# A change to a kernel

A Trainium2 kernel in raw Bass. Each change is traced through the code before it is run; then its result is given, and at the end why.

## The inputs

From the reference program:

~~~python
kernel_name = 'mk_decoder_preln_d2_seqx_r8_c6e62e'
~~~

The reference program's inputs, by name, type and shape:

~~~text
x: float32 [32, 128, 128]
ctx_1024: float32 [32, 128, 128]
L0_attn_w_q: float32 [128, 128]
L0_attn_w_k: float32 [128, 128]
L0_attn_w_v: float32 [128, 128]
L0_attn_w_o: float32 [128, 128]
L0_attn_rel_bias_table: float32 [32, 16]
L0_xattn_Wq: float32 [1024, 128]
L0_xattn_bq: float32 [1024]
L0_xattn_Wk: float32 [1024, 128]
L0_xattn_bk: float32 [1024]
L0_xattn_Wv: float32 [1024, 128]
L0_xattn_bv: float32 [1024]
L0_xattn_Wo: float32 [128, 1024]
L0_xattn_bo: float32 [128]
L0_ffn_Wg: float32 [128, 8]
L0_ffn_bg: float32 [8]
L0_ffn_W1: float32 [8, 128, 512]
L0_ffn_b1: float32 [8, 512]
L0_ffn_W2: float32 [8, 512, 128]
L0_ffn_b2: float32 [8, 128]
L0_ffn_gamma: float32 [128]
L0_ffn_beta: float32 [128]
L1_attn_w_q: float32 [1024, 128]
L1_attn_w_kv: float32 [128, 128]
L1_attn_w_out: float32 [128, 1024]
L1_attn_ln_g: float32 [128]
L1_attn_ln_b: float32 [128]
L1_attn_lno_g: float32 [128]
L1_attn_lno_b: float32 [128]
L1_xattn_Wq: float32 [128, 128]
L1_xattn_bq: float32 [128]
L1_xattn_Wk: float32 [128, 128]
L1_xattn_bk: float32 [128]
L1_xattn_Wv: float32 [128, 128]
L1_xattn_bv: float32 [128]
L1_xattn_Wo: float32 [128, 128]
L1_xattn_bo: float32 [128]
L1_ffn_expert_sel: float32 [64, 128]
L1_ffn_keys: float32 [64, 128, 128]
L1_ffn_values: float32 [64, 128, 128]
~~~

## The kernel

This version passes the check below. Parts that the changes do not touch are left out, as marked.

~~~python
from collections import namedtuple
from contextlib import ExitStack, contextmanager
import numpy as np
import concourse.bass as bass
from concourse import mybir
# ... lines 6 to 11 stand in the diff
ACT = mybir.ActivationFunctionType
AX_X = mybir.AxisListType.X
P = 128
NSEQ = 32
H = 16
DH = P // H
HG = 4
NG = H // HG
REP = 4
VW = 32
HID = 1024
HC = HID // P
EPS = 1e-5
# ... lines 25 to 28 left out
        self.sem = [nc.alloc_semaphore(f"{phase_name}_{name}_{s}") for s in range(slots)]
        self.per_turn, self.credit = per_turn, credit
    def at(self, turn, item=0):
        return turn * self.per_turn + (item + 1 + self.credit)
@contextmanager
def phase(nc):
    before = nc.snapshot_sems()
# ... lines 36 to 47 left out
def open_stages(eng, *opened):
    for stage in opened:
        for s in stage.sem:
            eng.sem_inc(s, stage.credit)
class Steps:
    def __init__(self, eng, sem, turn=0, per_turn=0):
        self.eng, self.sem, self.turn, self.per_turn, self.n, self.base = eng, sem, turn, per_turn, 0, 0
# ... lines 55 to 58 left out
    def after(self, n=None):
# ... lines 60 to 75 left out
        at = first = max([0] + [end[f] for f in follows])
# ... lines 77 to 99 left out
def run(eng, order, turns, stages, steps=None, per_turn=0):
    def call(name, s, i, group):
        stages[name](s, i) if group is None else stages[name](s, i, group)
    for name, s, late, group in order:
        if not late:
            call(name, s, 0, group)
    with eng.Fori(1, turns) as i:
        if steps:
            steps.enter(i - 1, per_turn)
        for name, s, late, group in order:
            call(name, s, i - 1 if late else i, group)
    if steps:
        steps.leave(turns - 1)
    for name, s, late, group in order:
        if late:
            call(name, s, turns - 1, group)
def norm_stats(dve, steps, gate, x, stat, mom, done):
    steps.mark(dve.bn_stats(stat, x))
    steps.after()
    dve.sem_inc(gate, 1)
    steps.mark(dve.bn_aggr(mom, stat))
    steps.after()
    dve.tensor_scalar(mom[:, 1:2], mom[:, 1:2], EPS, None, ALU.add).then_inc(done, 1)
# ... lines 123 to 125 left out
def layer0_attention(nc, a, xres, scratch):
    SL = 4
    TURNS = NSEQ // SL
    PERIOD = 14.5
    LATENCY = 0.3
    with phase(nc) as ctx:
        def sb(name, shape, dt=F32):
            return ctx.enter_context(nc.sbuf_tensor(name, shape, dt))
        def sem(name):
            return nc.alloc_semaphore(name)
# ... lines 136 to 153 left out
        rstd = sb("rstd", [P, SL])
        xn, xt = sb("xn", [P, SL, P]), sb("xt", [P, SL, P])
# ... lines 156 to 158 left out
        nmx, eh = sb("nmx", [P, SL, H]), sb("eh", [P, SL, H * P])
        pt = sb("pt", [P, SL, H * P])
        rcp = sb("rcp", [P, SL, H])
        ao, aot = sb("ao", [P, SL, P]), sb("aot", [P, SL, P])
# ... lines 163 to 170 left out
        consts, consts_g, act_consts = sem("consts"), sem("consts_g"), sem("act_consts")
        vsteps, vgate, tgate = sem("vsteps"), sem("vgate"), sem("tgate")
        ctx_in = Stage(nc, "a0", "ctx_in", SL)
        t = stages(nc, "a0", SL, (
            "var", "rstd", "xn", "xt_ps", "xt", "v_ps", "v", "qk",
            "o_ps", "o", "ot_ps", "ao", "aot_ps", "aot", "x1_ps", "x1",
            "c_ps", "c", "g_ps", "g", "s_ps", "vo_ps", "e", "vo", "x2_ps", "colmax"), ("sh_ps", "nmx", "eh", "pt_ps", "pt"), ("qk_ps", "high"))
        def normed(n, before):
            return [("dve", ("norm", n), 0.75, before), ("pool", ("power", n), 0.5, [("dve", ("norm", n))]),
                    ("dve", ("centre", n), 0.3, [("pool", ("power", n))]),
                    ("pe", ("turn", n), 0.25, [("dve", ("centre", n))]),
                    ("act", ("turned", n), 0.2, [("pe", ("turn", n))])]
        order = timetable(
# ... lines 184 to 189 left out
            [task for g in range(NG) for task in (
                ("pe", ("scores", g), 0.7, [("dve", "split")] if g == 0 else [("act", "value")] if g == 1 else
                 [("act", ("exps", g - 2))]),
                ("dve", ("row_max", g), 0.65, [("pe", ("scores", g))]),
                ("act", ("exps", g), 1.1, [("dve", ("row_max", g))]))] +
            [task for g in range(NG) for task in (
                ("pe", ("turn_weights", g), 0.5,
                 [("act", ("exps", g)), ("act", ("exps", g + 2) if g < 2 else ("weights", g - 2))]),
                ("act", ("weights", g), 0.5, [("pe", ("turn_weights", g))]))] +
            [("pe", ("weigh", g), 0.45, [("act", ("weights", NG - 1))]) for g in range(NG)] +
            [("act", "heads", 0.5, [("pe", ("weigh", g)) for g in range(NG)]),
             ("pe", "turn_heads", 0.5, [("act", "heads")]),
             ("dve", "divide", 0.55, [("pe", "turn_heads")]),
             ("pe", "turn_out", 0.25, [("dve", "divide")]),
# ... lines 204 to 219 left out
        def _(sp):
# ... lines 221 to 239 left out
            open_stages(sp, ctx_in)
            with sp.Fori(0, TURNS) as i:
# ... lines 242 to 245 left out
        def _(pool):
            pool.memset(neghalf[:, :], -0.5).then_inc(consts_g, 1)
            pool.memset(ones[:, :], 1.0).then_inc(consts_g, 1)
            pool.memset(va[:, :, :, DH + 1:VW], 0.0).then_inc(consts_g, 1)
            pool.memset(va[:, :, :, DH:DH + 1], 1.0).then_inc(consts_g, 1)
            pool.wait_ge(consts_g, 4)
            open_stages(pool, t.rstd)
            def power(s, i, n):
                pool.wait_ge(t.var.sem[s], i * 2 + (n + 2))
                pool.tensor_tensor(rstd[:, s:s + 1], mom[:, s, 1:2], neghalf[:, :],
                                   ALU.pow).then_inc(t.rstd.sem[s], 1)
            run(pool, order["pool"], TURNS, {"power": power})
        @block.vector
        def _(dve):
            open_stages(dve, t.var, t.xn, t.qk, t.nmx, t.colmax, t.ao, t.vo, t.x1)
            dve.wait_ge(w_in, 16 * 18)
            dve.tensor_scalar(wq[:, :], wq[:, :], DH ** -0.5, None, ALU.mult).then_inc(consts, 1)
# ... lines 263 to 268 left out
            sc = 64 ** -0.5
            dve.wait_ge(fold_ps, 1)
            dve.wait_ge(consts_g, 4)
            dve.tensor_scalar(wqk[:, :], bank[1][0][:, 0:P], sc, None, ALU.mult).then_inc(fold_ready, 1)
            dve.tensor_scalar(ucol[:, :], bank[1][0][:, P:P + 1], sc, None, ALU.mult).then_inc(fold_ready, 1)
            dve.tensor_scalar(wr[:, :], ones[:, :], bank[1][0][:, P + 1:P + 2], sc, ALU.mult,
                              ALU.mult).then_inc(fold_ready, 1)
            dve.tensor_scalar(crow[:, :], ones[0:1, :], bank[1][1][0:1, P:P + 1], sc, ALU.mult,
                              ALU.mult).then_inc(fold_ready, 1)
# ... lines 278 to 281 left out
            def norm(s, i, n):
                if n:
                    dve.wait_ge(t.x1.sem[s], t.x1.at(i))
                dve.sem_inc(vgate, 1)
                steps.mark(dve.bn_stats(stat[:, s, :], xres[:, i * SL + s, :]))
                steps.after()
                dve.sem_inc(vgate, 1)
                steps.mark(dve.bn_aggr(mom[:, s, :], stat[:, s, :]))
                steps.after()
                dve.tensor_scalar(mom[:, s, 1:2], mom[:, s, 1:2], EPS, None,
                                  ALU.add).then_inc(t.var.sem[s], 1)
            def centre(s, i, n):
                dve.wait_ge(t.rstd.sem[s], i * 2 + (n + 2))
                dve.sem_inc(vgate, 1)
                dve.tensor_scalar(xn[:, s, :], xres[:, i * SL + s, :], mom[:, s, 0:1], rstd[:, s:s + 1],
                                  ALU.subtract, ALU.mult).then_inc(t.xn.sem[s], 1)
            def split(s, i):
                dve.wait_ge(t.high.sem[s], t.high.at(i, 0))
                dve.scalar_tensor_tensor(qs[:, s, :], qh[:, s, :], lowq[:, 0:1], bank[s][1][:, :],
                                         ALU.mult, ALU.add)
                dve.wait_ge(t.high.sem[s], t.high.at(i, 1))
                dve.scalar_tensor_tensor(ks[:, s, :], kh[:, s, :], lowk[:, 0:1], bank[s][0][:, :],
                                         ALU.mult, ALU.add).then_inc(t.qk.sem[s], 1)
            def row_max(s, i, g):
                dve.wait_ge(t.sh_ps.sem[s], t.sh_ps.at(i, g))
                dve.tensor_reduce(nmx[:, s, g * HG:(g + 1) * HG],
                                  bank[s][g % 2][:, :].rearrange("p (h k) -> p h k", h=HG),
                                  AX_X, ALU.max, negate=True).then_inc(t.nmx.sem[s], 1)
            def divide(s, i):
# ... lines 311 to 314 left out
                dve.tensor_tensor(ao[:, s, :].rearrange("p (h d) -> p h d", h=H), o[:, :, 0:DH],
                                  rcp[:, s, :].unsqueeze(2).to_broadcast([P, H, DH]),
                                  ALU.mult).then_inc(t.ao.sem[s], 1)
            def add1(s, i):
                dve.wait_ge(t.x1_ps.sem[s], t.x1_ps.at(i))
                dve.sem_inc(vgate, 1)
                dve.tensor_tensor(xres[:, i * SL + s, :], xres[:, i * SL + s, :], bank[s][1][:, 0:P],
                                  ALU.add).then_inc(t.x1.sem[s], 1)
            def col_max(s, i):
                dve.wait_ge(t.s_ps.sem[s], t.s_ps.at(i))
                dve.tensor_reduce(nmax[:, s:s + 1], bank[s][0][:, 0:P], AX_X, ALU.max,
                                  negate=True).then_inc(t.colmax.sem[s], 1)
            def scale_v(s, i):
# ... lines 328 to 331 left out
                dve.tensor_scalar(vo[:, s, :], bank[s][1][:, 0:P], einv[:, s:s + 1], None,
                                  ALU.mult).then_inc(t.vo.sem[s], 1)
            def add2(s, i):
                dve.wait_ge(t.x2_ps.sem[s], t.x2_ps.at(i))
                dve.sem_inc(vgate, 1)
                dve.tensor_tensor(xres[:, i * SL + s, :], xres[:, i * SL + s, :], bank[s][0][:, 0:P], ALU.add)
            run(dve, order["dve"], TURNS, {
                "norm": norm, "centre": centre, "split": split, "row_max": row_max,
                "divide": divide, "add1": add1, "col_max": col_max, "scale_v": scale_v, "add2": add2}, steps, SL * 6)
        @block.scalar
        def _(act):
            open_stages(act, t.xt, t.high, t.v, t.eh, t.pt, t.o, t.aot, t.c, t.g, t.e)
            act.wait_ge(consts_g, 4)
# ... lines 345 to 357 left out
            def exps(s, i, g):
                act.wait_ge(t.nmx.sem[s], t.nmx.at(i, g))
                for h in range(g * HG, (g + 1) * HG):
                    m = act.activation(eh[:, s, h * P:(h + 1) * P], bank[s][g % 2][:, h % HG * P:(h % HG + 1) * P],
                                       ACT.Exp, bias=nmx[:, s, h:h + 1])
# ... lines 363 to 383 left out
            run(act, order["act"], TURNS, {
                "turned": turned, "high": high, "value": value, "exps": exps, "weights": weights,
                "heads": heads, "out_turned": out_turned, "ctx_turned": ctx_turned, "keys": keys, "exp_cols": exp_cols})
        @block.tensor
        def _(pe):
            open_stages(pe, t.xt_ps, t.qk_ps, t.v_ps, t.sh_ps, t.pt_ps, t.o_ps, t.ot_ps, t.aot_ps,
# ... lines 390 to 409 left out
            pe.wait_ge(consts_g, 4)
            pe.wait_ge(bias_in, 32)
            def turn(s, i, n):
                pe.wait_ge(t.xn.sem[s], i * 2 + (n + 2))
                pe.transpose(bank[s][0][:, 0:P], xn[:, s, :], ident[:, :]).then_inc(t.xt_ps.sem[s], 1)
# ... lines 415 to 425 left out
            def scores(s, i, g):
                if g == 1:
                    pe.wait_ge(t.v.sem[s], t.v.at(i))
                    pe.sem_inc(tgate, 1)
                if g >= 2:
                    pe.wait_ge(t.eh.sem[s], t.eh.at(i, g - 2))
                    pe.sem_inc(tgate, 1)
# ... lines 433 to 465 left out
            def turn_out(s, i):
                pe.wait_ge(t.ao.sem[s], t.ao.at(i))
                pe.transpose(bank[s][0][:, 0:P], ao[:, s, :], ident[:, :]).then_inc(t.aot_ps.sem[s], 1)
# ... lines 469 to 499 left out
def normed_and_turned(nc, ctx, name, xres, xall, number_of_experts):
    TG = 4
    GROUPS = NSEQ // TG
    RING = 4
    PER_BANK = 512 // number_of_experts
    NL = -(-NSEQ // PER_BANK)
    def sb(n, shape, dt=F32):
        return ctx.enter_context(nc.sbuf_tensor(f"{name}_{n}", shape, dt))
    def sem(n):
        return nc.alloc_semaphore(f"{name}_{n}")
    ident, neghalf = sb("ident", [P, P]), sb("neghalf", [P, NSEQ])
    stat, mom, rstd = sb("stat", [P, NSEQ, 6]), sb("mom", [P, NSEQ, 2]), sb("rstd", [P, NSEQ])
    xn, xt = sb("xn", [P, NSEQ, P]), sb("xt", [P, NSEQ, P])
    turned = [ctx.enter_context(nc.psum_tensor(f"{name}_turned{b}", [P, 512], F32)) for b in range(RING)]
    logits = [ctx.enter_context(nc.psum_tensor(f"{name}_logits{b}", [P, 512], F32)) for b in range(NL)]
    w_in, pow_ready, stats_done, aggr_done, var_ready, rstd_ready, xn_ready = (
        sem("w_in"), sem("neghalf_ready"), sem("stats_done"), sem("aggr_done"), sem("var"), sem("rstd_ready"),
# ... lines 517 to 523 left out
    def pool_part(pool):
# ... lines 525 to 527 left out
        pool.tensor_tensor(rstd[:, :], mom[:, :, 1], neghalf[:, :], ALU.pow).then_inc(rstd_ready, 1)
    def dve_part(dve):
# ... lines 530 to 537 left out
        dve.tensor_scalar(mom[:, :, 1], mom[:, :, 1], EPS, None, ALU.add).then_inc(var_ready, 1)
# ... lines 539 to 576 left out
def layer0_routing(nc, a, xres, xall, acc, weight, xs):
    E, TG = 8, 4
    with phase(nc) as ctx:
        def sb(name, shape, dt=F32):
            return ctx.enter_context(nc.sbuf_tensor(f"r0_{name}", shape, dt))
        def sem(name):
            return nc.alloc_semaphore(f"r0_{name}")
# ... lines 584 to 587 left out
        logit, top, idx = sb("logit", [P, NSEQ, E]), sb("top", [P, NSEQ, 8]), sb("idx", [P, NSEQ, 8], U32)
# ... lines 589 to 613 left out
        def _(dve):
# ... lines 615 to 624 left out
            dve.tensor_tensor(gap[:, :], top[:, :, 1], top[:, :, 0], ALU.subtract).then_inc(gap_ready, 1)
# ... lines 626 to 645 left out
            dve.tensor_tensor(weight[:, :, :], weight[:, :, :], second[:, :, :], ALU.add).then_inc(weight_ready, 1)
            for g in range(n.groups):
                dve.wait_ge(bias_ps, g + 1)
                dve.tensor_tensor(n.rows(acc, g), n.rows(n.xn, g), by_bias[g % 2][:, :], ALU.add).then_inc(acc_ready, 1)
# ... lines 650 to 684 left out
def experts(nc, ctx_name, w1_dram, w2_dram, b1_dram, weight, xall, acc, n_experts, chunks, func):
    SL = 2
    TG = 4
    GROUPS = NSEQ // TG
    UP, DOWN = 4, 4
    TURNS = n_experts // SL
    N = SL * GROUPS
    RING, LEAD = (8, 3) if chunks == 1 else (2, 1)
    by_pool = [chunks == 1 and g % 4 != 3 for g in range(N)]
    SPLIT_AT = 2
    with phase(nc) as ctx:
        def sb(name, shape, dt=F32):
            return ctx.enter_context(nc.sbuf_tensor(f"{ctx_name}_{name}", shape, dt))
        def sem(name):
            return nc.alloc_semaphore(f"{ctx_name}_{name}")
# ... lines 700 to 712 left out
        w_high, w_split, pgate = sem("w_high"), sem("w_split"), sem("pgate")
# ... lines 714 to 731 left out
        def _(sp):
            sp.sem_inc(added, N)
            with sp.Fori(0, TURNS) as i:
# ... lines 735 to 743 left out
        def _(pool):
            pool.sem_inc(w_split, SL)
            def split_weights(i, s):
                pool.wait_ge(w_in[s], i * 32 + 32)
                pool.wait_ge(added, i * N + (s + 1) * GROUPS)
                pool.sem_inc(pgate, 1)
# ... lines 750 to 765 left out
        def _(pe):
            pe.sem_inc(up_ps, UP)
            pe.sem_inc(down_ps, RING)
# ... lines 769 to 801 left out
        def _(act):
            act.sem_inc(hidden_ready, UP)
            with act.Fori(0, TURNS) as i:
# ... lines 805 to 819 left out
        def _(dve):
            dve.sem_inc(mine_ready, 1)
            def add(i, n):
# ... lines 823 to 828 left out
                for k in range(TG):
                    q = g * TG + k
                    m = dve.scalar_tensor_tensor(acc[:, q, :], down[n % DOWN][:, k * P:(k + 1) * P],
                                                 mine[:, s, q:q + 1], acc[:, q, :], ALU.mult, ALU.add)
                m.then_inc(added, 1)
            def step(i, n, last):
# ... lines 835 to 837 left out
                add(i, n)
# ... lines 839 to 842 left out
def layer1_self_attention(nc, a, xres, acc):
    SL = 4
    TURNS = NSEQ // SL
# ... lines 846 to 849 left out
    with phase(nc) as ctx:
        def sb(name, shape, dt=F32):
            return ctx.enter_context(nc.sbuf_tensor(f"s1_{name}", shape, dt))
        def sem(name):
            return nc.alloc_semaphore(f"s1_{name}")
# ... lines 855 to 862 left out
        stat, mom, rstd = sb("stat", [P, SL, 6]), sb("mom", [P, SL, 2]), sb("rstd", [P, SL])
        y, xn, xt = sb("y", [P, SL, P]), sb("xn", [P, SL, P]), sb("xt", [P, SL, P])
        qt, kt, va = sb("qt", [P, SL, HC, P]), sb("kt", [P, SL, P]), sb("va", [P, SL, D + 1])
        nmx, ex = sb("nmx", [P, SL, H]), sb("ex", [P, SL, H * P])
        pt, rcp = sb("pt", [P, SL, H * P]), sb("rcp", [P, SL, H])
        ao, aot = sb("ao", [P, SL, HID]), sb("aot", [P, SL, HC, P])
        bank = [[ctx.enter_context(nc.psum_tensor(f"s1_bank{s}{b}", [P, 512], F32)) for b in range(2)]
                for s in range(SL)]
        w_in, consts_g, consts, vsteps, vgate, tgate = (
            sem("w_in"), sem("consts_g"), sem("consts"), sem("vsteps"), sem("vgate"), sem("tgate"))
        t = stages(nc, "s1", SL, (
            "var", "rstd", "xn", "xt_ps", "xt", "qa_ps", "qb_ps", "qa", "qb", "kv_ps", "kv",
            "aot_ps", "aota", "aotb", "out_ps", "ffn_added", "x_normed"), ("s_ps", "nmx", "e", "pt_ps", "pt", "o_ps", "ao"))
        NLOADS = 11
        def normed(n, before, use, length):
            return [("dve", ("norm", n), 0.75, before), ("pool", ("power", n), 0.5, [("dve", ("norm", n))]),
                    ("dve", (use, n), length, [("pool", ("power", n))])]
        order = timetable(
# ... lines 881 to 889 left out
            [task for g in range(NG) for task in (
                ("pe", ("scores", g), 1.1, ([("act", "keys_values")] + [("dve", "queries_b")] if g < 2 else
                                            [("act", ("exps", g - 2))])),
                ("dve", ("row_max", g), 0.65, [("pe", ("scores", g))]),
                ("act", ("exps", g), 1.1, [("dve", ("row_max", g))]))] +
            [task for g in range(NG) for task in (
                ("pe", ("turn_weights", g), 0.5,
                 [("act", ("exps", g)), ("act", ("exps", g + 2) if g < 2 else ("weights", g - 2))]),
                ("act", ("weights", g), 0.5, [("pe", ("turn_weights", g))]))] +
            [task for g in range(NG) for task in (
                ("pe", ("weigh", g), 0.9, [("act", ("weights", g + 2))] if g < 2 else [("dve", ("divide", g - 2))]),
                ("dve", ("divide", g), 0.65, [("pe", ("weigh", g))]))] +
            [("pe", "turn_out", 0.95, [("dve", ("divide", NG - 1))]),
# ... lines 903 to 908 left out
        def _(sp):
# ... lines 910 to 914 left out
            for n, src in enumerate((a.L0_ffn_gamma, a.L0_ffn_beta, a.L1_attn_lno_g, a.L1_attn_lno_b)):
                sp.dma_start(rows[:, n, :], src.rearrange("(a d) -> a d", a=1).to_broadcast([P, P])).then_inc(w_in, 16)
        @block.gpsimd
        def _(pool):
            pool.memset(neghalf[:, :], -0.5).then_inc(consts_g, 1)
            pool.memset(va[:, :, D:D + 1], 1.0).then_inc(consts_g, 1)
            pool.wait_ge(consts_g, 2)
            open_stages(pool, t.rstd)
            def power(s, i, n):
                pool.wait_ge(t.var.sem[s], i * NORMS + (n + 2))
                pool.tensor_tensor(rstd[:, s:s + 1], mom[:, s, 1:2], neghalf[:, :],
                                   ALU.pow).then_inc(t.rstd.sem[s], 1)
            run(pool, order["pool"], TURNS, {"power": power})
        @block.vector
        def _(dve):
            open_stages(dve, t.var, t.xn, t.qb, t.nmx, t.ao, t.aotb, t.ffn_added, t.x_normed)
            dve.wait_ge(w_in, 16 * (NLOADS + 1))
            dve.wait_ge(consts_g, 2)
            dve.tensor_copy(identb[:, :], ident[:, :]).then_inc(consts, 1)
            dve.tensor_copy(mask[:, :, :], mask_f[:, :].unsqueeze(1).to_broadcast([P, HG, P])).then_inc(consts, 1)
            dve.tensor_scalar(wq[:, :], wq[:, :], 1.0 / D, None, ALU.mult).then_inc(consts, 1)
            steps = Steps(dve, vsteps)
            def normed_rows(s, i, n):
                return (acc[:, i * SL + s, :], xres[:, i * SL + s, :], xn[:, s, :], bank[s][0][:, 0:P])[n]
            def norm(s, i, n):
# ... lines 940 to 945 left out
                dve.sem_inc(vgate, 1)
                norm_stats(dve, steps, vgate, normed_rows(s, i, n), stat[:, s, :], mom[:, s, :], t.var.sem[s])
            def centred(s, i, n, dst):
                dve.wait_ge(t.rstd.sem[s], i * NORMS + (n + 2))
                dve.sem_inc(vgate, 1)
                return dve.tensor_scalar(dst, normed_rows(s, i, n), mom[:, s, 0:1], rstd[:, s:s + 1],
                                         ALU.subtract, ALU.mult)
            def centre(s, i, n):
                done = t.x_normed if n == 1 else t.xn
                centred(s, i, n, xn[:, s, :]).then_inc(done.sem[s], 1)
            def gain_and_add(s, i, n):
# ... lines 957 to 959 left out
                steps.mark(dve.tensor_tensor(y[:, s, :], y[:, s, :], rows[:, gain, :], ALU.mult))
                steps.after()
                steps.mark(dve.tensor_tensor(y[:, s, :], y[:, s, :], rows[:, gain + 1, :], ALU.add))
                steps.after()
                dve.sem_inc(vgate, 1)
                added = dve.tensor_tensor(x, x, y[:, s, :], ALU.add)
# ... lines 966 to 971 left out
            def row_max(s, i, g):
                dve.wait_ge(t.s_ps.sem[s], t.s_ps.at(i, g))
                dve.tensor_reduce(nmx[:, s, g * HG:(g + 1) * HG],
                                  bank[s][g % 2][:, :].rearrange("p (h k) -> p h k", h=HG),
                                  AX_X, ALU.max, negate=True).then_inc(t.nmx.sem[s], 1)
            def divide(s, i, g):
# ... lines 978 to 981 left out
                dve.tensor_tensor(ao[:, s, g * HG * D:(g + 1) * HG * D].rearrange("p (h d) -> p h d", h=HG),
                                  o[:, :, 0:D], rcp[:, s, g * HG:(g + 1) * HG].unsqueeze(2).to_broadcast([P, HG, D]),
                                  ALU.mult).then_inc(t.ao.sem[s], 1)
# ... lines 985 to 988 left out
            run(dve, order["dve"], TURNS, {
                "norm": norm, "centre": centre, "gain_and_add": gain_and_add, "queries_b": queries_b,
                "row_max": row_max, "divide": divide, "out_b": out_b}, steps, SL * 18)
        @block.scalar
        def _(act):
            open_stages(act, t.xt, t.qa, t.kv, t.e, t.pt, t.aota)
# ... lines 995 to 1007 left out
            def exps(s, i, g):
                act.wait_ge(t.nmx.sem[s], t.nmx.at(i, g))
                for h in range(g * HG, (g + 1) * HG):
                    m = act.activation(ex[:, s, h * P:(h + 1) * P], bank[s][g % 2][:, h % HG * P:(h % HG + 1) * P],
                                       ACT.Exp, bias=nmx[:, s, h:h + 1])
# ... lines 1013 to 1020 left out
            run(act, order["act"], TURNS, {
                "turned": turned, "queries_a": queries_a, "keys_values": keys_values, "exps": exps,
                "weights": weights, "out_a": out_a})
        @block.tensor
        def _(pe):
            open_stages(pe, t.xt_ps, t.qa_ps, t.qb_ps, t.kv_ps, t.s_ps, t.pt_ps, t.o_ps, t.aot_ps,
# ... lines 1027 to 1029 left out
            pe.wait_ge(consts_g, 2)
            def turn(s, i):
                pe.wait_ge(t.xn.sem[s], t.xn.at(i))
                pe.transpose(bank[s][0][:, 0:P], xn[:, s, :], ident[:, :]).then_inc(t.xt_ps.sem[s], 1)
# ... lines 1034 to 1046 left out
            def scores(s, i, g):
# ... lines 1048 to 1052 left out
                pe.sem_inc(tgate, 1)
# ... lines 1054 to 1070 left out
            def weigh(s, i, g):
                if g < 2:
                    pe.wait_ge(t.pt.sem[s], t.pt.at(i, NG - 2 + g))
                else:
                    pe.wait_ge(t.ao.sem[s], t.ao.at(i, g - 2))
# ... lines 1076 to 1080 left out
            def turn_out(s, i):
                pe.wait_ge(t.ao.sem[s], t.ao.at(i, NG - 1))
                for c in range(HC):
                    m = pe.transpose(bank[s][c // 4][:, c % 4 * P:(c % 4 + 1) * P], ao[:, s, c * P:(c + 1) * P],
# ... lines 1085 to 1092 left out
            run(pe, order["pe"], TURNS, {
                "turn": turn, "queries": queries, "keys_values": keys_values, "scores": scores,
                "turn_weights": turn_weights, "weigh": weigh, "turn_out": turn_out,
                "project_out": project_out})
def layer1_cross_attention(nc, a, xres):
    SL = 4
    TURNS = NSEQ // SL
    PERIOD = 19.0
    LATENCY = 0.35
    KEEP = P // 10
    NBIAS = 2 * P
    COPIES = {"qh": (0, 1), "ql": (2, 3), "kh": (0, 2), "kl": (1, 3)}
    with phase(nc) as ctx:
        def sb(name, shape, dt=F32):
            return ctx.enter_context(nc.sbuf_tensor(f"c1_{name}", shape, dt))
        def sem(name):
            return nc.alloc_semaphore(f"c1_{name}")
# ... lines 1110 to 1113 left out
        left1, left2 = sb("left1", [1, NBIAS]), sb("left2", [1, NBIAS])
        bias = sb("bias", [3, NBIAS], BF16)
        onesb = sb("onesb", [3, P], BF16)
        ident, neghalf = sb("ident", [P, P]), sb("neghalf", [P, 1])
        stat, mom, rstd = sb("stat", [P, SL, 6]), sb("mom", [P, SL, 2]), sb("rstd", [P, SL])
        xn, xt = sb("xn", [P, SL, P]), sb("xt", [P, SL, P])
        cx, ct = sb("cx", [P, SL, P]), sb("ct", [P, SL, P])
        qh, kh = sb("qh", [P, SL, P], F16), sb("kh", [P, SL, P], F16)
        ql, kl = sb("ql", [P, SL, P], F16), sb("kl", [P, SL, P], F16)
        qs, ks = sb("qs", [P, SL, 4 * P], F16), sb("ks", [P, SL, 4 * P], F16)
        va, ot = sb("va", [P, SL, H, VW]), sb("ot", [P, SL, NG * P])
        sc = sb("sc", [P, SL, H * P])
        rest = sb("rest", [P, SL, HG, P])
# ... lines 1127 to 1133 stand in the diff
        picks = sem("picks")
        w_in, consts_g, parts_ready, bias_in, vsteps, vgate, tgate = (
            sem("w_in"), sem("consts_g"), sem("parts"), sem("bias_in"), sem("vsteps"), sem("vgate"), sem("tgate"))
        ctx_in = Stage(nc, "c1", "ctx_in", SL)
        t = stages(nc, "c1", SL, (
            "var", "rstd", "xn", "xt_ps", "xt", "c_ps", "c", "q_ps", "k_ps", "qs_ps", "ks_ps", "v_ps", "qh", "kh", "low", "v", "qk",
            "o_ps", "o", "ot_ps", "ao", "aot_ps", "aot", "x_ps"), ("s_ps", "s", "top8", "nmx", "rest", "next8", "over", "e", "kept", "pt_ps", "pt"))
        order = timetable(
            [("dve", "norm", 0.75, []),
             ("pool", "power", 0.50, [("dve", "norm")]),
             ("dve", "centre", 0.30, [("pool", "power")]),
             ("pe", "turn", 0.40, [("dve", "centre")]),
             ("act", "turned", 0.40, [("pe", "turn")]),
             ("pe", "project", 1.00, [("act", "turned")]),
             ("act", "high", 0.60, [("pe", "project")]),
             ("dve", "low", 0.70, [("act", "high")]),
             ("pe", "spread", 1.70, [("dve", "low")]),
             ("act", "spread", 1.20, [("pe", "spread")]),
             ("pe", "value", 0.40, [("act", "spread")]),
# ... lines 1153 to 1164 stand in the diff
                ("act", ("weights", g), 0.50, [("pe", ("turn_weights", g))]))] +
            [("pe", ("weigh", g), 0.45, [("act", ("weights", NG - 1))]) for g in range(NG)] +
            [("act", "heads", 0.6, [("pe", ("weigh", g)) for g in range(NG)]),
             ("pe", "turn_heads", 0.5, [("act", "heads")]),
             ("dve", "divide", 0.55, [("pe", "turn_heads")]),
             ("pe", "turn_out", 0.25, [("dve", "divide")]),
             ("act", "out_turned", 0.25, [("pe", "turn_out")]),
             ("pe", "project_out", 0.40, [("act", "out_turned")]),
             ("dve", "add", 0.25, [("pe", "project_out")])], PERIOD, LATENCY, SL)
        block = ctx.enter_context(nc.Block())
        @block.sync
        def _(sp):
# ... lines 1177 to 1183 left out
            for dst, src in ((bq, a.L1_xattn_bq), (bk, a.L1_xattn_bk)):
                sp.dma_start(dst[:, :], src.rearrange("(p a) -> p a", a=1)).then_inc(w_in, 16)
            sp.wait_ge(parts_ready, 6)
            sp.dma_start(bias[:, :], parts[:, :, :]).then_inc(bias_in, 16)
            open_stages(sp, ctx_in)
            with sp.Fori(0, TURNS) as i:
                for s in range(SL):
                    sp.wait_ge(t.c_ps.sem[s], t.c_ps.at(i, -1))
                    sp.dma_start(cx[:, s, :], a.ctx_1024[i * SL + s]).then_inc(ctx_in.sem[s], 16)
        @block.gpsimd
        def _(pool):
            pool.memset(neghalf[:, :], -0.5).then_inc(consts_g, 1)
# ... lines 1196 to 1216 stand in the diff
            dve.tensor_scalar(wq[:, :], wq[:, :], DH ** -0.5, None, ALU.mult)
            dve.tensor_scalar(bq[:, :], bq[:, :], DH ** -0.5, None, ALU.mult).then_inc(parts_ready, 1)
            dve.wait_ge(parts_ready, 1)
            dve.wait_ge(picks, len(COPIES))
            for part, copies in COPIES.items():
                for copy in copies:
                    dve.tensor_copy(pick[part][:, :, :, copy, :],
                                    ident[:, :].rearrange("p (g j d) -> p j g d", g=NG, j=HG)).then_inc(picks, 1)
            dve.tensor_copy(parts[:, 0, :], brow[:, :]).then_inc(parts_ready, 1)
            dve.wait_ge(parts_ready, 2)
            dve.tensor_tensor(left1[:, :], brow[:, :], parts[:, 0, :], ALU.subtract).then_inc(parts_ready, 1)
            dve.wait_ge(parts_ready, 3)
# ... lines 1229 to 1234 left out
            def norm(s, i):
                dve.sem_inc(vgate, 1)
                norm_stats(dve, steps, vgate, xres[:, i * SL + s, :], stat[:, s, :], mom[:, s, :], t.var.sem[s])
            def centre(s, i):
                dve.wait_ge(t.rstd.sem[s], t.rstd.at(i))
                dve.sem_inc(vgate, 1)
                dve.tensor_scalar(xn[:, s, :], xres[:, i * SL + s, :], mom[:, s, 0:1], rstd[:, s:s + 1],
                                  ALU.subtract, ALU.mult).then_inc(t.xn.sem[s], 1)
            def low(s, i):
                dve.wait_ge(t.qh.sem[s], t.qh.at(i))
                dve.scalar_tensor_tensor(ql[:, s, :], bank[s][1][:, 0:P], bq[:, 0:1], qh[:, s, :], ALU.add, ALU.subtract)
                dve.wait_ge(t.kh.sem[s], t.kh.at(i))
                dve.scalar_tensor_tensor(kl[:, s, :], bank[s][0][:, 0:P], bk[:, 0:1], kh[:, s, :], ALU.add, ALU.subtract
                                         ).then_inc(t.low.sem[s], 1)
            def top8(s, i, g):
                dve.wait_ge(t.s.sem[s], t.s.at(i, g))
                dve.sem_inc(vgate, 1)
                for h in range(g * HG, (g + 1) * HG):
                    m = dve.max(top[:, s, h, :], sc[:, s, h * P:(h + 1) * P])
# ... lines 1254 to 1261 stand in the diff
            def next8(s, i, g):
                dve.wait_ge(t.rest.sem[s], t.rest.at(i, g))
                dve.sem_inc(vgate, 1)
# ... lines 1265 to 1276 stand in the diff
                steps.mark(dve.reciprocal(rcp[:, s, :], o[:, :, DH]))
                steps.after()
                dve.tensor_tensor(ao[:, s, :].rearrange("p (h d) -> p h d", h=H), o[:, :, 0:DH],
                                  rcp[:, s, :].unsqueeze(2).to_broadcast([P, H, DH]),
                                  ALU.mult).then_inc(t.ao.sem[s], 1)
            def add(s, i):
                dve.wait_ge(t.x_ps.sem[s], t.x_ps.at(i))
                dve.sem_inc(vgate, 1)
# ... lines 1285 to 1291 stand in the diff
            act.wait_ge(consts_g, 4)
            act.wait_ge(w_in, 16 * 14)
            act.wait_ge(parts_ready, 1)
            def turned(s, i):
                act.wait_ge(t.c_ps.sem[s], t.c_ps.at(i))
                act.copy(ct[:, s, :], bank[s][1][:, 0:P]).then_inc(t.c.sem[s], 1)
                act.wait_ge(t.xt_ps.sem[s], t.xt_ps.at(i))
                act.copy(xt[:, s, :], bank[s][0][:, 0:P]).then_inc(t.xt.sem[s], 1)
            def high(s, i):
                act.wait_ge(t.q_ps.sem[s], t.q_ps.at(i))
                act.activation(qh[:, s, :], bank[s][1][:, 0:P], ACT.Identity, bias=bq[:, 0:1]).then_inc(t.qh.sem[s], 1)
                act.wait_ge(t.k_ps.sem[s], t.k_ps.at(i))
                act.activation(kh[:, s, :], bank[s][0][:, 0:P], ACT.Identity, bias=bk[:, 0:1]).then_inc(t.kh.sem[s], 1)
# ... lines 1305 to 1313 left out
            def scores(s, i, g):
                act.wait_ge(t.s_ps.sem[s], t.s_ps.at(i, g))
                act.copy(sc[:, s, g * 512:(g + 1) * 512], bank[s][g % 2][:, :]).then_inc(t.s.sem[s], 1)
            def exps(s, i, g):
                act.wait_ge(t.kept.sem[s], t.kept.at(i, g - 1))
                act.wait_ge(t.nmx.sem[s], t.nmx.at(i, g))
                for h in range(g * HG, (g + 1) * HG):
                    m = act.activation(ex[:, s, h % HG * P:(h % HG + 1) * P], sc[:, s, h * P:(h + 1) * P],
                                       ACT.Exp, bias=nmx[:, s, h:h + 1])
# ... lines 1323 to 1332 left out
            run(act, order["act"], TURNS, {
                "turned": turned, "high": high, "spread": spread, "value": value, "scores": scores, "exps": exps,
                "weights": weights, "heads": heads, "out_turned": out_turned})
        @block.tensor
        def _(pe):
            open_stages(pe, t.xt_ps, t.c_ps, t.q_ps, t.k_ps, t.qs_ps, t.ks_ps, t.v_ps, t.s_ps, t.pt_ps, t.o_ps, t.ot_ps, t.aot_ps, t.x_ps)
            pe.wait_ge(w_in, 16 * 14)
            pe.wait_ge(parts_ready, 6)
            pe.wait_ge(picks, 3 * len(COPIES))
            pe.wait_ge(bias_in, 16)
            pe.wait_ge(consts_g, 4)
            def add_row(out, first):
                pe.matmul(out, onesb[:, :], bias[:, first:first + P], start=True, stop=False)
            def turn(s, i):
                pe.wait_ge(t.xn.sem[s], t.xn.at(i))
                pe.wait_ge(ctx_in.sem[s], i * 16 + 17)
                pe.transpose(bank[s][1][:, 0:P], cx[:, s, :], ident[:, :]).then_inc(t.c_ps.sem[s], 1)
                pe.transpose(bank[s][0][:, 0:P], xn[:, s, :], ident[:, :]).then_inc(t.xt_ps.sem[s], 1)
# ... lines 1351 to 1355 left out
            def spread(s, i):
                pe.wait_ge(t.low.sem[s], t.low.at(i))
# ... lines 1358 to 1364 left out
            def value(s, i):
                pe.wait_ge(t.qk.sem[s], t.qk.at(i))
                pe.sem_inc(tgate, 1)
# ... lines 1368 to 1370 left out
            def scores(s, i, g):
# ... lines 1372 to 1377 left out
                pe.sem_inc(tgate, 1)
# ... lines 1379 to 1383 left out
            def turn_weights(s, i, g):
# ... lines 1385 to 1388 left out
                pe.wait_ge(t.kept.sem[s], t.kept.at(i, g))
                for j in range(HG):
                    h = g * HG + j
                    m = pe.transpose(bank[s][g % 2][:, j * P:(j + 1) * P], sc[:, s, h * P:(h + 1) * P], ident[:, :])
# ... lines 1393 to 1407 left out
            def turn_out(s, i):
                pe.wait_ge(t.ao.sem[s], t.ao.at(i))
                pe.transpose(bank[s][0][:, 0:P], ao[:, s, :], ident[:, :]).then_inc(t.aot_ps.sem[s], 1)
            def project_out(s, i):
                pe.wait_ge(t.aot.sem[s], t.aot.at(i))
                pe.sem_inc(tgate, 1)
# ... lines 1414 to 1416 left out
            run(pe, order["pe"], TURNS, {
                "turn": turn, "project": project, "spread": spread, "value": value, "scores": scores, "turn_weights": turn_weights,
                "weigh": weigh, "turn_heads": turn_heads, "turn_out": turn_out, "project_out": project_out})
def layer1_experts(nc, a, xres, xs, ys, out):
    E, KEPT, TG, SB = 64, 4, 4, 8
    BANKS = NSEQ // SB
    TILES = NSEQ * KEPT + E
    GROUPS = TILES // TG
    RING = 6
    TURNS = GROUPS // RING
# ... lines 1427 to 1429 left out
    with phase(nc) as ctx:
        def sb(name, shape, dt=F32):
            return ctx.enter_context(nc.sbuf_tensor(f"e1_{name}", shape, dt))
        def sem(name):
            return nc.alloc_semaphore(f"e1_{name}")
# ... lines 1435 to 1438 left out
        stat, mom, rstd = sb("stat", [P, NSEQ, 6]), sb("mom", [P, NSEQ, 2]), sb("rstd", [P, NSEQ])
        xn, xt = sb("xn", [P, NSEQ, P]), sb("xt", [P, 2, TG * P])
        sel, rest, top = sb("sel", [P, NSEQ, E]), sb("rest", [P, SB, E]), sb("top", [P, NSEQ, 8])
# ... lines 1442 to 1446 left out
        whose = sb("whose", [1, TILES], I32)
        place, kept = sb("place", [P, NSEQ, E]), sb("kept", [P, NSEQ, 8])
        slot, slot_hi, slot_lo, slot_tile = (sb("slot", [P, SB, KEPT], I32), sb("slot_hi", [P, SB, KEPT], I32),
                                             sb("slot_lo", [P, SB, KEPT], I32), sb("slot_tile", [P, SB, KEPT], I32))
        address = sb("address", [P, NSEQ, KEPT], I32)
# ... lines 1452 to 1459 left out
        w_in, consts_g, consts = sem("w_in"), sem("consts_g"), sem("consts")
        unit_in = [sem(f"unit_in{r}") for r in range(WR)]
        unit_high, unit_low = sem("unit_high"), sem("unit_low")
        vsteps, var_ready, rstd_ready, xn_ready = sem("vsteps"), sem("var"), sem("rstd"), sem("xn")
# ... lines 1464 to 1478 left out
        def flow(eng, first, second, third):
# ... lines 1480 to 1492 left out
            with eng.Fori(0, TURNS - 1) as i:
                turn(i, False)
            turn(TURNS - 1, True)
        @block.sync
        def _(sp):
# ... lines 1498 to 1505 left out
            for r in range(RING):
                sp.sem_inc(y_out[r], 16)
# ... lines 1508 to 1523 left out
            with sp.Fori(0, TURNS - 1) as i:
                turn(i, False)
            turn(TURNS - 1, True)
# ... lines 1527 to 1532 left out
        def _(pool):
            pool.memset(neghalf[:, :], -0.5).then_inc(consts_g, 1)
            pool.memset(ones[:, :], 1.0).then_inc(consts_g, 1)
            pool.wait_ge(consts_g, 2)
            def power(b):
                pool.wait_ge(var_ready, b + 1)
                pool.tensor_tensor(rstd[:, b * SB:(b + 1) * SB], mom[:, b * SB:(b + 1) * SB, 1],
                                   neghalf[:, 0:SB], ALU.pow).then_inc(rstd_ready, 1)
            def low(u):
# ... lines 1542 to 1545 left out
            power(0)
            power(1)
            for u in range(0, 3):
                low(u)
            power(2)
            for u in range(3, 8):
                low(u)
            power(3)
            for u in range(8, UNITS):
                low(u)
            for b in range(BANKS):
                pool.wait_ge(address_ready, b + 1)
                for q in range(b * SB, (b + 1) * SB):
                    for k in range(KEPT):
                        pool.indirect_dma_start(xs, bass.IndirectOffsetOnAxis(ap=address[:, q, k:k + 1], axis=0),
                                                xn[:, q, :], None).then_inc(scattered, 16)
            for r in range(RING):
                pool.wait_ge(y_out[r], 16 * (TURNS + 1))
# ... lines 1564 to 1571 left out
        def _(dve):
            steps = Steps(dve, vsteps)
            def stats(b):
# ... lines 1575 to 1582 left out
                dve.tensor_scalar(mom[:, b * SB:(b + 1) * SB, 1], mom[:, b * SB:(b + 1) * SB, 1], EPS, None,
                                  ALU.add).then_inc(var_ready, 1)
            def centre(b):
                dve.wait_ge(rstd_ready, b + 1)
                for q in range(b * SB, (b + 1) * SB):
                    m = dve.tensor_scalar(xn[:, q, :], xres[:, q, :], mom[:, q, 0:1], rstd[:, q:q + 1],
                                          ALU.subtract, ALU.mult)
                m.then_inc(xn_ready, 1)
            def choose(b):
                seqs = range(b * SB, (b + 1) * SB)
                dve.wait_ge(sel_ready, b + 1)
                for q in seqs:
                    m = dve.max(top[:, q, :], sel[:, q, :])
                steps.mark(m)
                steps.after()
                steps.mark(dve.tensor_scalar(top[:, b * SB:(b + 1) * SB, KEPT:8], top[:, b * SB:(b + 1) * SB, KEPT:8],
                                             0.0, -1.0, ALU.mult, ALU.add))
                steps.after()
                for q in seqs:
                    m = dve.match_replace(rest[:, q % SB, :], top[:, q, :], sel[:, q, :], -1.0)
                steps.mark(m)
                steps.after()
                dve.tensor_scalar(mine[:, b * SB:(b + 1) * SB, :], rest[:, :, :], 0.0, None,
                                  ALU.is_lt).then_inc(mine_ready, 1)
                dve.wait_ge(mine_ready, b + 1)
                steps.mark(dve.tensor_reduce(in_bank[:, :], mine[:, b * SB:(b + 1) * SB, :].rearrange("p s e -> p e s"),
                                             AX_X, ALU.add))
                steps.after()
                dve.tensor_tensor(earlier[:, b + 1, :], earlier[:, b, :], in_bank[:, :], ALU.add
# ... lines 1612 to 1615 left out
            dve.tensor_scalar(edges[:, :], number[:, 0:NSEQ], float(P), None, ALU.mult).then_inc(consts, 1)
            for k in range(TILES // E):
                dve.tensor_scalar(tile_no[:, k * E:(k + 1) * E], number[0:E, :], float(k * E), None,
                                  ALU.add).then_inc(consts, 1)
            dve.memset(earlier[:, 0, :], 0.0).then_inc(earlier_ready, 1)
            dve.wait_ge(consts, 2 + TILES // E)
            dve.tensor_tensor(upto_me[:, :], before_me[:, :], ident[:, :], ALU.add).then_inc(consts, 1)
# ... lines 1623 to 1636 left out
            dve.wait_ge(consts_g, 2)
# ... lines 1638 to 1641 left out
            steps.mark(dve.tensor_reduce(tiles[:, :], filled[:, :], AX_X, ALU.add))
            steps.after()
            dve.tensor_scalar(slots_row[:, :], ones[0:E, :], tiles[:, 0:1], float(P), ALU.mult,
                              ALU.mult).then_inc(tiles_ready, 1)
            dve.tensor_scalar(tiles_row[:, :], ones[0:E, :], tiles[:, 0:1], None, ALU.mult).then_inc(tiles_ready, 1)
            def addresses(b):
                part = slice(b * SB, (b + 1) * SB)
                dve.wait_ge(place_ps, b + 1)
                steps.mark(dve.scalar_tensor_tensor(
                    place[:, part, :].rearrange("p s e -> p (s e)"), logits[b][:, :], 1.0,
                    mine[:, part, :].rearrange("p s e -> p (s e)"), ALU.add, ALU.mult))
                steps.after()
                for q in range(b * SB, (b + 1) * SB):
                    m = dve.max(kept[:, q, :], place[:, q, :])
                steps.mark(m)
                steps.after()
                steps.mark(dve.tensor_scalar(slot[:, :, :], kept[:, part, 0:KEPT], -1.0, None, ALU.add))
# ... lines 1659 to 1674 left out
            dve.tensor_scalar(past[:, :], tile_no[:, :], last_tile[:, 0:1], None, ALU.is_ge).then_inc(past_ready, 1)
# ... lines 1676 to 1678 left out
            dve.tensor_scalar(whose[:, :], counts[0:1, 64:64 + TILES], float(E - 1), float(4 * P), ALU.min,
                              ALU.mult).then_inc(whose_ready, 1)
            for b in range(BANKS):
                part = slice(b * SB, (b + 1) * SB)
                for k in range(KEPT):
                    steps.mark(dve.tensor_tensor(same[:, :, :], place[:, part, :],
                                                 kept[:, part, k:k + 1].to_broadcast([P, SB, E]), ALU.is_equal))
# ... lines 1686 to 1690 left out
            dve.sem_inc(xl_ready, 2)
            dve.sem_inc(hl_ready, 2)
            dve.sem_inc(y_ready[0], 2)
# ... lines 1694 to 1710 left out
            dve.sem_inc(combined, CR)
# ... lines 1712 to 1723 left out
        def _(act):
# ... lines 1725 to 1744 left out
            act.sem_inc(xh_ready, 2)
            act.sem_inc(hh_ready, 2)
            act.sem_inc(y_ready[1], 2)
# ... lines 1748 to 1763 left out
        def _(pe):
            pe.sem_inc(rows_ps, RING)
            pe.sem_inc(up_ps, XR)
            pe.sem_inc(down_ps, XR)
# ... lines 1768 to 1792 left out
            for b in range(BANKS):
# ... lines 1794 to 1797 left out
                if b == 1:
                    pe.wait_ge(consts, 6)
                    pe.wait_ge(consts_g, 2)
# ... lines 1801 to 1936 left out
~~~

## The check

Each version is built for the chip and then run in the instruction-level simulator with its race detector on. The run must end, and the outputs must be finite and agree with the reference within bounds. A version can fail by a data race, a semaphore race, a deadlock, NaN or inf, wrong values, a read of memory that it has not written, or a refusal by the build. The simulator fills memory that was never written with NaN and refuses most reads of bytes that still belong to an earlier tile.

## Change 1, to the kernel above

~~~diff
--- before.py
+++ after.py
@@ -6,6 +6,7 @@
 F32 = mybir.dt.float32
 F16 = mybir.dt.float16
 BF16 = mybir.dt.bfloat16
+U8 = mybir.dt.uint8
 U32 = mybir.dt.uint32
 I32 = mybir.dt.int32
 ALU = mybir.AluOpType
@@ -1127,7 +1128,7 @@
         top, next_ = sb("top", [P, SL, H, 8]), sb("next", [P, SL, H, 8])
         nmx = sb("nmx", [P, SL, H])
         ex, pt = sb("ex", [P, SL, HG * P]), sb("pt", [P, SL, H * P])
-        over = sb("over", [P, SL, HG, P], BF16)
+        over, minus = sb("over", [P, SL, HG, P], I32), sb("minus", [P, 1])
         rcp, ao, aot = sb("rcp", [P, SL, H]), sb("ao", [P, SL, P]), sb("aot", [P, SL, P])
         bank = [[ctx.enter_context(nc.psum_tensor(f"c1_bank{s}{b}", [P, 512], F32)) for b in range(2)]
                 for s in range(SL)]
@@ -1153,12 +1154,13 @@
              ("act", "value", 0.20, [("pe", "value")])] +
             score_tasks("scores", 0.5, "act", "scores", 0.5, [("act", "spread")], [("act", "value")]) +
             [task for g in range(NG) for task in (
-                ("dve", ("top8", g), 0.85, [("act", ("scores", g))]),
-                ("dve", ("rest", g), 0.95, [("dve", ("top8", g))] + ([("dve", ("next8", g - 1))] if g else [])),
-                ("act", ("exps", g), 1.15, [("dve", ("rest", g))] + ([("pool", ("keep", g - 1))] if g else [])),
-                ("dve", ("next8", g), 0.85, [("dve", ("rest", g))]),
-                ("dve", ("above", g), 0.75, [("dve", ("next8", g))] + ([("pool", ("keep", g - 1))] if g else [])),
-                ("pool", ("keep", g), 1.25, [("dve", ("above", g)), ("act", ("exps", g))]))] +
+                ("dve", ("top8", g), 1.10, [("act", ("scores", g))]),
+                ("pool", ("negate", g), 0.30, [("dve", ("top8", g))]),
+                ("dve", ("rest", g), 1.40, [("dve", ("top8", g))] + ([("dve", ("next8", g - 1))] if g else [])),
+                ("act", ("exps", g), 1.55, [("pool", ("negate", g))] + ([("pool", ("keep", g - 1))] if g else [])),
+                ("dve", ("next8", g), 1.10, [("dve", ("rest", g))]),
+                ("pool", ("above", g), 1.20, [("dve", ("next8", g))] + ([("pool", ("keep", g - 1))] if g else [])),
+                ("pool", ("keep", g), 1.20, [("pool", ("above", g)), ("act", ("exps", g))]))] +
             [task for g in range(NG) for task in (
                 ("pe", ("turn_weights", g), 0.85,
                  [("pool", ("keep", g)), ("act", ("scores", NG - 1))] + ([("act", ("weights", g - 2))] if g > 1 else [])),
@@ -1196,21 +1198,31 @@
             pool.memset(va[:, :, :, DH + 1:VW], 0.0).then_inc(consts_g, 1)
             pool.memset(va[:, :, :, DH:DH + 1], 1.0).then_inc(consts_g, 1)
             pool.memset(onesb[:, :], 1.0).then_inc(consts_g, 1)
-            pool.wait_ge(consts_g, 4)
-            open_stages(pool, t.rstd)
+            pool.memset(minus[:, :], -1.0).then_inc(consts_g, 1)
+            pool.wait_ge(consts_g, 5)
+            open_stages(pool, t.rstd, t.nmx, t.over, t.kept)
             def power(s, i):
                 pool.wait_ge(t.var.sem[s], t.var.at(i))
                 pool.tensor_tensor(rstd[:, s:s + 1], mom[:, s, 1:2], neghalf[:, :],
                                    ALU.pow).then_inc(t.rstd.sem[s], 1)
+            def negate(s, i, g):
+                pool.wait_ge(t.top8.sem[s], t.top8.at(i, g))
+                pool.tensor_tensor(nmx[:, s, g * HG:(g + 1) * HG], top[:, s, g * HG:(g + 1) * HG, 0],
+                                   minus[:, :].to_broadcast([P, HG]), ALU.mult).then_inc(t.nmx.sem[s], 1)
+            def above(s, i, g):
+                pool.wait_ge(t.next8.sem[s], t.next8.at(i, g))
+                pool.tensor_tensor(over[:, s, :, :], sc[:, s, g * 512:(g + 1) * 512].rearrange("p (h k) -> p h k", h=HG),
+                                   next_[:, s, g * HG:(g + 1) * HG, KEEP - 9:KEEP - 8].to_broadcast([P, HG, P]),
+                                   ALU.is_ge).then_inc(t.over.sem[s], 1)
             def keep(s, i, g):
                 pool.wait_ge(t.over.sem[s], t.over.at(i, g))
                 pool.wait_ge(t.e.sem[s], t.e.at(i, g))
                 pool.tensor_tensor(sc[:, s, g * 512:(g + 1) * 512].rearrange("p (h k) -> p h k", h=HG), over[:, s, :, :],
                                    ex[:, s, :].rearrange("p (h k) -> p h k", h=HG), ALU.mult).then_inc(t.kept.sem[s], 1)
-            run(pool, order["pool"], TURNS, {"power": power, "keep": keep})
+            run(pool, order["pool"], TURNS, {"power": power, "negate": negate, "above": above, "keep": keep})
         @block.vector
         def _(dve):
-            open_stages(dve, t.var, t.xn, t.low, t.top8, t.nmx, t.rest, t.next8, t.over, t.kept, t.ao)
+            open_stages(dve, t.var, t.xn, t.low, t.top8, t.rest, t.next8, t.ao)
             dve.wait_ge(w_in, 16 * 14)
             for part in COPIES:
                 dve.memset(pick[part][:, :, :, :, :], 0.0).then_inc(picks, 1)
@@ -1254,8 +1266,7 @@
                 m.then_inc(t.top8.sem[s], 1)
             def rest_of_scores(s, i, g):
                 dve.wait_ge(t.top8.sem[s], t.top8.at(i, g))
-                dve.tensor_scalar(nmx[:, s, g * HG:(g + 1) * HG], top[:, s, g * HG:(g + 1) * HG, 0], -1.0, None,
-                                  ALU.mult).then_inc(t.nmx.sem[s], 1)
+                dve.wait_ge(t.next8.sem[s], t.next8.at(i, g - 1))
                 for h in range(g * HG, (g + 1) * HG):
                     m = dve.match_replace(rest[:, s, h % HG, :], top[:, s, h, :], sc[:, s, h * P:(h + 1) * P], -3.0e38)
                 m.then_inc(t.rest.sem[s], 1)
@@ -1265,12 +1276,6 @@
                 for h in range(g * HG, (g + 1) * HG):
                     m = dve.max(next_[:, s, h, :], rest[:, s, h % HG, :])
                 m.then_inc(t.next8.sem[s], 1)
-            def above(s, i, g):
-                dve.wait_ge(t.next8.sem[s], t.next8.at(i, g))
-                dve.wait_ge(t.kept.sem[s], t.kept.at(i, g - 1))
-                dve.tensor_tensor(over[:, s, :, :], sc[:, s, g * 512:(g + 1) * 512].rearrange("p (h k) -> p h k", h=HG),
-                                  next_[:, s, g * HG:(g + 1) * HG, KEEP - 9:KEEP - 8].to_broadcast([P, HG, P]),
-                                  ALU.is_ge).then_inc(t.over.sem[s], 1)
             def divide(s, i):
                 dve.wait_ge(t.ot_ps.sem[s], t.ot_ps.at(i))
                 o = bank[s][0][:, :].rearrange("p (h d) -> p h d", h=H)
@@ -1285,7 +1290,7 @@
                 dve.tensor_tensor(xres[:, i * SL + s, :], xres[:, i * SL + s, :], bank[s][1][:, 0:P], ALU.add)
             run(dve, order["dve"], TURNS, {
                 "norm": norm, "centre": centre, "low": low, "top8": top8, "rest": rest_of_scores,
-                "next8": next8, "above": above, "divide": divide, "add": add}, steps, SL * 3)
+                "next8": next8, "divide": divide, "add": add}, steps, SL * 3)
         @block.scalar
         def _(act):
             open_stages(act, t.xt, t.c, t.qh, t.kh, t.qk, t.v, t.s, t.e, t.pt, t.o, t.aot)
~~~

### Trace

1. The hunks in order.
 - Constants: adds `U8`.
 - Buffers: `over` goes from BF16 to I32, and `minus` [P,1] F32 is new.
 - Timetable: `negate` on Pool is new, `above` moves to Pool, `exps` follows `negate`, and durations change.
 - Pool: a fifth `consts_g` memset, `open_stages(pool, t.rstd, t.nmx, t.over, t.kept)`, and the functions `negate` and `above`.
 - Vector: its `open_stages` loses nmx, over and kept. `rest_of_scores` loses the nmx multiply and gains a wait on next8. `above` goes, with its waits on next8 and kept. The `run` table shrinks.

2. `U8` has no use in any printed changed line. `over` per partition was 4·4·128·2 = 4096 bytes and is 8192 now, and `minus` adds 4 bytes. The large printed tiles (sc and pt 32768 each; ex, rest, va, ot 8192 each; xn, xt, cx, ct 2048 each) stay well below the 208 KiB that the Trainium skill's SBUF page calls usable. Some tiles are in lines left out, so no full total is formed. Growth is about 4 KiB.

3. `consts_g`: is any wait for 4 now met by the wrong memset? Pool issues neghalf (1), the va zeros (2), the va ones (3), onesb (4), minus (5). ScalarE and TensorE wait for 4 and use at most the first four. Only Pool reads `minus`, after `pool.wait_ge(consts_g, 5)`. The increments come from one engine's queue, and the skill's tensor page gives GPSIMD as strict FIFO per Q7 core. A memset signals only once all cores are done, so the fourth signal has the first four behind it. This closes.

4. Semaphore opening: each of nmx, over and kept leaves the Vector list and enters the Pool list, so its credit is added once. nmx is now incremented by Pool `negate`, over by Pool `above`, kept by Pool `keep`, so all later increments share the engine that opens them. next8, top8 and rest remain on Vector in both roles. No stage keeps two producers.

5. `negate`, first trip, s=0, i=0, g=0: it waits `t.top8.at(0,0)` = 1+credit, which `m.then_inc(t.top8.sem[s], 1)` raises after the last of four `dve.max`. It reads `top[:,0,0:4,0]`, shape [P,4], times `minus` broadcast to [P,4], and writes `nmx[:,0,0:4]`. Middle trip i=3, g=2: the wait is 12+3+credit = 15+credit, over columns 8:12. Last trip i=7, g=3: 28+4+credit = 32+credit, columns 12:16. The value is -max, as before.
 Could top8 of the next turn overwrite `top` under `negate`? top8(i+1,g) waits for `t.s`, incremented by ScalarE after exps(i,g), and that waited for nmx(i,g). Could `negate` overwrite `nmx` under exps of the previous turn? The same chain runs through top8 and s behind those exps on the strict FIFO ScalarE queue. Both close.

6. `rest_of_scores`: the nmx multiply stood between the top8 wait and the first `match_replace`; it is gone. For g=0 the new wait is `at(i,-1)` = 4i+credit: at i=0 only the credit, at i=3 12+credit, at i=7 28+credit. For g=1, i=0 it is 1+credit, met by next8(0,0). Is that next8 earlier on the Vector queue? The timetable lists `("dve", ("next8", g - 1))` as a predecessor of rest for g>0. For g=0 the earlier turn's next8(3) must come first. With 19.0 per sequence and SL=4 the apparent turn is 76, while one sequence's chain up to next8(3) sums to roughly 20 before latency. The body of timetable is left out; by these durations the order is kept and no self-wait arises. The wait also orders overwriting of `rest` after its read.

7. `above` on Pool: it waits next8(i,g), whose increment follows rest(i,g), top8(i,g) and s(i,g), so `sc` and `next_` are written. `KEEP - 9:KEEP - 8` with KEEP=12 is 3:4, broadcast to [P,4,128]; shapes agree with `over[:, s, :, :]`.
 Can next8(i+1,g) overwrite `next_` early? above(i,g) signals over, keep signals kept, and `turn_weights` waits for kept before the next turn's scores can reach top8. Closed. Can `keep` overwrite `sc` under a reader? It waits over (behind next8 and the match_replace reads) and e (behind exps). Closed.

8. The removed `dve.wait_ge(t.kept.sem[s], t.kept.at(i, g - 1))` protected `over` from being rewritten while keep(g-1) read it. With `above` on Pool, is that still ordered? Timetable puts keep(g-1) before above(g), both on Pool. They address the same partitions of `over[:, s]`, so each Q7 core meets only its own 16 partitions. The skill's GPSIMD page says core k starts instruction N+1 once it finishes its share of N, and its warning concerns reading what a different core wrote. Here a core writes after its own reads, which that account orders. The read after write, above to keep, has `pool.wait_ge(t.over.sem[s], t.over.at(i, g))`. How strictly the race detector treats a write after a same-engine read is a residual doubt.

9. Operand legality: all new Pool operands are in SBUF, so the GPSIMD ban on PSUM is not met. `negate` is float32 throughout. `above` takes two float32 inputs to an int32 output of 0 or 1. `keep` multiplies int32 by float32 into float32; the skill says the ordinary elementwise path computes in fp32. The exact-integer path is for add with all dtypes equal. Whether the build accepts `is_ge` with these dtypes on Pool, the Trainium skill does not say; Pool already runs `ALU.pow` here.

10. Deadlock over engines: exps(g) needs negate(g) and keep(g-1); keep(g-1) needs above(g-1) and exps(g-1); above(g) needs next8(g); rest(g) needs next8(g-1). All go forward, and each of these waits has a timetable edge or an earlier-turn predecessor. Engine load per sequence is about 17 on Vector and 11.3 on Pool, below 19.

11. Weighing: values are unchanged, credits are moved whole, and each cross-engine hazard has a chain. The riskiest new access is above(g) rewriting `over` after keep(g-1), for which step 8 has the per-core account and its residual doubt. The second risk is the dtype mix of the Pool comparison. A pass is the forecast.

Verdict before the run: it passes the check (chance of passing: 69 in 100).

### Result

The version was refused by the build.

~~~text
AssertionError: tensor_tensor on nc.gpsimd: an integer is_ge needs in0, in1 and out of one dtype, got dt.float32, dt.float32 and dt.int32 (neuron-cc: NCC_EBIR028 "Integer TensorTensor operation is_ge requires matching dtypes for all operands"); convert first, or use nc.vector.tensor_tensor
  line 1222, in _: run(pool, order["pool"], TURNS, {"power": power, "negate": negate, "above": above, "keep": keep})
  line 106, in run: call(name, s, 0, group)
  line 103, in call: stages[name](s, i) if group is None else stages[name](s, i, group)
  line 1214, in above: pool.tensor_tensor(over[:, s, :, :], sc[:, s, g * 512:(g + 1) * 512].rearrange("p (h k) -> p h k", h=HG),
~~~

## Why change 1 failed

Another version passed the same check. Against the failing version (the hunks that bear on the fault; 3 others are left out):

~~~diff
--- before.py
+++ after.py
@@ -1128,11 +1127,11 @@
         top, next_ = sb("top", [P, SL, H, 8]), sb("next", [P, SL, H, 8])
         nmx = sb("nmx", [P, SL, H])
         ex, pt = sb("ex", [P, SL, HG * P]), sb("pt", [P, SL, H * P])
-        over, minus = sb("over", [P, SL, HG, P], I32), sb("minus", [P, 1])
+        over, minus = sb("over", [P, SL, HG, P], BF16), sb("minus", [P, 1])
         rcp, ao, aot = sb("rcp", [P, SL, H]), sb("ao", [P, SL, P]), sb("aot", [P, SL, P])
         bank = [[ctx.enter_context(nc.psum_tensor(f"c1_bank{s}{b}", [P, 512], F32)) for b in range(2)]
                 for s in range(SL)]
-        picks = sem("picks")
+        picks, pgate = sem("picks"), sem("pgate")
         w_in, consts_g, parts_ready, bias_in, vsteps, vgate, tgate = (
             sem("w_in"), sem("consts_g"), sem("parts"), sem("bias_in"), sem("vsteps"), sem("vgate"), sem("tgate"))
         ctx_in = Stage(nc, "c1", "ctx_in", SL)
@@ -1211,9 +1210,12 @@
                                    minus[:, :].to_broadcast([P, HG]), ALU.mult).then_inc(t.nmx.sem[s], 1)
             def above(s, i, g):
                 pool.wait_ge(t.next8.sem[s], t.next8.at(i, g))
-                pool.tensor_tensor(over[:, s, :, :], sc[:, s, g * 512:(g + 1) * 512].rearrange("p (h k) -> p h k", h=HG),
-                                   next_[:, s, g * HG:(g + 1) * HG, KEEP - 9:KEEP - 8].to_broadcast([P, HG, P]),
-                                   ALU.is_ge).then_inc(t.over.sem[s], 1)
+                pool.wait_ge(t.kept.sem[s], t.kept.at(i, g - 1))
+                pool.sem_inc(pgate, 1)
+                for h in range(g * HG, (g + 1) * HG):
+                    m = pool.tensor_scalar(over[:, s, h % HG, :], sc[:, s, h * P:(h + 1) * P],
+                                           next_[:, s, h, KEEP - 9:KEEP - 8], None, ALU.is_ge)
+                m.then_inc(t.over.sem[s], 1)
             def keep(s, i, g):
                 pool.wait_ge(t.over.sem[s], t.over.at(i, g))
                 pool.wait_ge(t.e.sem[s], t.e.at(i, g))
~~~

Change 1 declares `over` as I32 and moves the comparison to Pool as one `pool.tensor_tensor(over[:, s, :, :], ...)` with `ALU.is_ge`. Its inputs, `sc` and `next_`, come from `sb` with the default `dt=F32`. The operands are therefore float32, float32 and int32. The message states the deciding rule: on `nc.gpsimd` an integer `is_ge` in `tensor_tensor` needs in0, in1 and out of one dtype. The assertion fires inside `above`, called through `stages[name](s, i, group)` in the line of `run` that issues `call(name, s, 0, group)`, which is the first, unlooped pass over the order. `power` and `negate` are float32 throughout and raise nothing there.

The repair sets `over` back to BF16, so no operand is an integer, and replaces the single instruction by four `pool.tensor_scalar(over[:, s, h % HG, :], ..., None, ALU.is_ge)` calls, with the threshold as a [P, 1] scalar. Both changes take the instruction outside the stated rule: the mask is no longer an integer and the instruction is no longer `tensor_tensor`. The mask's values are kept, since 0 and 1 are exact in bfloat16. Whether BF16 alone would satisfy the builder is not run. The passing kernel had the comparison as `dve.tensor_tensor` into BF16, so it was neither on `nc.gpsimd` nor into an integer, and the rule did not apply there.

On a chip. The build refuses this version, so no program exists and nothing reaches a chip.

The trace in hindsight. Step 9 went wrong. It had the facts, "`above` takes two float32 inputs to an int32 output of 0 or 1", and then left the builder's acceptance open and leaned on "Pool already runs `ALU.pow` here". That `pow` has float32 in all three operands, so it says nothing about an integer output. The diff showed both halves of the risk at once: `BF16` became `I32`, and the engine became `pool`. A dtype changed together with an engine move was a reason to ask whether the new engine's form of the instruction restricts dtypes; the skill's GPSIMD page shows one such case, exact integer add only with all dtypes one 32-bit integer type. The step cited that and set it aside.

Step 8's claim that the lost wait on kept is closed by per-core order follows the skill's GPSIMD page but is untested here: the repair restores `pool.wait_ge(t.kept.sem[s], t.kept.at(i, g - 1))`, which does not show that the wait is needed. The failing version was refused before any race check, so whether that omission would be flagged is not run. Step 10's load figures are timetable estimates and did not bear on the result.

To carry over. When an elementwise comparison moves to `nc.gpsimd` and its output dtype changes in the same edit, list the dtype of in0, in1 and out: as the message puts it, an integer `is_ge` in `tensor_tensor` there needs in0, in1 and out of one dtype; that equal dtypes are enough is not shown here.
